# A change to a kernel

A Trainium2 kernel in Tile for eight cores. Each change is traced through the code before it is run; then its result is given, and at the end why.

## The inputs

From the reference program:

~~~python
kernel_name = 'mk_xattn_seq_d1_seqx_r4_04629a'
~~~

The reference program's inputs, by name, type and shape, before any split over the cores:

~~~text
x: bfloat16 [4, 1024, 256]
ctx_1024: bfloat16 [4, 77, 256]
L0_xattn_sa_ln_g: bfloat16 [256]
L0_xattn_sa_ln_b: bfloat16 [256]
L0_xattn_sa_in_w: bfloat16 [768, 256]
L0_xattn_sa_in_b: bfloat16 [768]
L0_xattn_sa_out_w: bfloat16 [256, 256]
L0_xattn_sa_out_b: bfloat16 [256]
L0_xattn_ca_q_ln_g: bfloat16 [256]
L0_xattn_ca_q_ln_b: bfloat16 [256]
L0_xattn_ca_kv_ln_g: bfloat16 [256]
L0_xattn_ca_kv_ln_b: bfloat16 [256]
L0_xattn_ca_in_w: bfloat16 [768, 256]
L0_xattn_ca_in_b: bfloat16 [768]
L0_xattn_ca_out_w: bfloat16 [256, 256]
L0_xattn_ca_out_b: bfloat16 [256]
L0_xattn_moe_ln_g: bfloat16 [256]
L0_xattn_moe_ln_b: bfloat16 [256]
L0_xattn_router_w: bfloat16 [8, 256]
L0_xattn_router_b: bfloat16 [8]
L0_xattn_e_fc1_w: bfloat16 [8, 1024, 256]
L0_xattn_e_fc1_b: bfloat16 [8, 1024]
L0_xattn_e_fc2_w: bfloat16 [8, 256, 1024]
L0_xattn_e_fc2_b: bfloat16 [8, 256]
~~~

## The kernel

This version passes the check below.

~~~python
import concourse.bass as bass
import concourse.tile as tile
from concourse import mybir
from concourse.libnrt import PhysicalAddress, get_dma_mask_from_physical, logical_to_physical_core_id
from concourse.masks import make_identity
BF = mybir.dt.bfloat16
F32 = mybir.dt.float32
U32 = mybir.dt.uint32
I32 = mybir.dt.int32
F16 = mybir.dt.float16
ACT = mybir.ActivationFunctionType
ALU = mybir.AluOpType
AX = mybir.AxisListType
P = 128
D = 256
S = 1024
OWN = 512
H = 16
NE = 8
FF = 1024
KC = 77
BLK = 64
NBLK = 24
NPAIR = NBLK // 2
SLOTS = BLK * NBLK
SAFE = 1e18
PRE = "L0_xattn_"
def input_shard_spec():
    b = ("core_a", "core_b")
    return {"x": (b, None, None), "ctx_1024": (b, None, None)}
def kernel(tc, ins, outs):
    nc = tc.nc
    w = {k[len(PRE):]: v for k, v in ins.items() if k.startswith(PRE)}
    with (
        tc.sbuf_pool(name="const", bufs=1) as cp,
        tc.sbuf_pool(name="work", bufs=2) as wp,
        tc.psum_pool(name="psum", bufs=1) as pp,
    ):
        Kernel(nc, tc, ins, w, outs[0], cp, wp, pp).run()
class SaUnit:
    def __init__(self, k, t, hq, kc):
        self.k, self.t, self.hq, self.kc = k, t, hq, kc
    def scores(self):
        k, kc = self.k, self.kc
        self.sc = k.big()
        for b in range(2):
            k.nc.tensor.matmul(self.sc[:, b, :].rearrange("p (h q) -> p h q", h=4), k.kT[:, self.hq, kc * P:(kc + 1) * P],
                               k.qM[:, self.hq, 4 * b:4 * b + 4, self.t * P:(self.t + 1) * P], start=True, stop=True)
    def exp(self):
        self.ex = self.k.wp.tile([P, 2, 512], BF, name="ex", tag="ex", bufs=4)
        self.k.nc.scalar.activation(self.ex[:], self.sc[:], ACT.Exp, scale=0.25)
    def av(self):
        k, kc, hq = self.k, self.kc, self.hq
        e = self.ex[:].rearrange("p a b -> p (a b)")
        if kc == 0:
            k.sa_acc = k.acc((P, 8, 32))
            k.nc.tensor.matmul(k.sa_acc[:].rearrange("p a b -> p (a b)"), k.zero[:, 0:P], k.zero[:, 0:256], start=True, stop=False)
        for h in range(8):
            k.nc.tensor.matmul(k.sa_acc[:, h, 0:17], e[:, h * P:(h + 1) * P], k.V[:, kc, hq * 8 + h, :], start=False, stop=kc == 7 and h == 7)
        if kc == 7:
            k.normalize(0, self.t, hq, k.sa_acc, k.a_tok)
            if hq == 1:
                k.side.append(k.chain(self.t))
class CaUnit:
    def __init__(self, k, t, hq, q2T):
        self.k, self.t, self.hq, self.q2T, self.done = k, t, hq, q2T, False
    def scores(self):
        k = self.k
        self.sc = k.big()
        f = self.sc[:].rearrange("p a b -> p (a b)")
        for h in range(8):
            k.nc.tensor.matmul(f[:KC, h * P:(h + 1) * P], k.k2M[:, self.hq, h, :], self.q2T[:, self.hq, :], start=True, stop=True)
    def exp(self):
        self.ex = self.k.wp.tile([P, 2, 512], BF, name="ex", tag="ex", bufs=4)
        self.k.nc.scalar.activation(self.ex[:KC], self.sc[:KC], ACT.Exp, scale=0.25)
    def av(self):
        k = self.k
        acc = k.misc((P, 8, 32))
        e = self.ex[:].rearrange("p a b -> p (a b)")
        for h in range(8):
            k.nc.tensor.matmul(acc[:, h, 0:17], e[:KC, h * P:(h + 1) * P], k.V2[:KC, self.hq * 8 + h, :], start=True, stop=True)
        k.normalize(1, self.t, self.hq, acc, k.a2_tok)
        self.done = True
class Kernel:
    def __init__(self, nc, tc, ins, w, out, cp, wp, pp):
        self.nc, self.tc, self.ins, self.w, self.out = nc, tc, ins, w, out
        self.cp, self.wp, self.pp = cp, wp, pp
        self.halves = pp.tile([P, 2, 256], F32, name="halves")
        self.turn = 0
        self.consts = {}
        self.accs = pp.tile([P, 2, 256], F32, name="accs")
        self.acc_turn = 0
    def big(self, shape=(P, 2, 512), dt=F32):
        return self.pp.tile(list(shape), dt, name="big", tag="big", bufs=3)
    def acc(self, shape=(P, 256)):
        self.acc_turn = 1 - self.acc_turn
        a = self.accs[:, self.acc_turn, :]
        if len(shape) == 3:
            a = a.rearrange("p (a b) -> p a b", a=shape[1])
        return a
    def misc(self, shape=(P, 256), dt=F32):
        self.turn = 1 - self.turn
        a = self.halves[:, self.turn, :]
        n = 1
        for d in shape[1:]:
            n *= d
        if dt != F32:
            a = a.bitcast(dt)
        a = a[0:shape[0], 0:n]
        if len(shape) == 3:
            a = a.rearrange("p (a b) -> p a b", a=shape[1])
        return a
    def const(self, shape, dt, name):
        if name not in self.consts:
            self.consts[name] = self.cp.tile(list(shape), dt, name=name)
        return self.consts[name]
    def run(self):
        self.load()
        E = mybir.EngineType
        with self.tc.manual_schedule(engines={E.PE, E.Activation, E.DVE, E.Pool}):
            self.start()
            self.prepare()
            self.attention()
            self.moe()
            safe = self.values()
            with self.tc.If(safe == 0, preferred_fallthrough_block=False):
                self.exact()
            self.gather()
    def load(self):
        nc, w = self.nc, self.w
        const = self.const
        ctx = self.ins["ctx_1024"]
        early = self.early = const([P, 3, 2048], BF, "early")
        self.xs = early[:, 0, :].rearrange("p (t d) -> p t d", t=8)
        self.vecE = const([3, D], BF, "vecE")
        self.vecL = const([7, D], BF, "vecL")
        self.wT = {nm: const([P, 2, 3 * D], BF, f"{nm}_wT") for nm in ("sa", "ca")}
        self.woT = {nm: const([P, 2, D], BF, f"{nm}_woT") for nm in ("sa", "ca")}
        self.bc = {}
        for nm in ("sa", "ca"):
            self.bc[nm, "v"] = const([P, D], BF, f"{nm}_vb")
            self.bc[nm, "o"] = const([P, D], BF, f"{nm}_ob")
        self.rb = const([P, NE], BF, "rb")
        self.rw = const([NE, D], BF, "rw")
        self.b1 = const([P, FF], BF, "b1")
        nc.gpsimd.memset(self.b1[:], 0.0)
        self.own = const([P, 2], F32, "own")
        nc.gpsimd.memset(self.own[:], 30000.0)
        self.b2 = const([NE, D], BF, "b2")
        self.cx = const([P, D], BF, "cx")
        self.w1T = const([P, NE, 2, FF], BF, "w1T")
        self.w2T = const([P, NE, 8, D], BF, "w2T")
        for i, k in enumerate(("sa_ln_g", "sa_ln_b")):
            nc.scalar.dma_start(out=self.vecE[i:i + 1, :], in_=w[k][:].unsqueeze(0))
        nc.scalar.dma_start(out=self.vecE[2:3, :], in_=w["sa_in_b"][0:256].unsqueeze(0))
        nc.scalar.preload_act_table_set("natural_log_exp_and_others")
        dma = nc.sync.dma_start
        self.load_x()
        nc.sync.dma_start_transpose(self.wT["sa"][:], w["sa_in_w"][:, :])
        dma(out=self.bc["sa", "v"][:], in_=w["sa_in_b"][512:768].partition_broadcast(P))
        dma(out=self.cx[:KC, :], in_=ctx[0, :, :])
        for i, k in enumerate(("ca_q_ln_g", "ca_q_ln_b", "ca_kv_ln_g", "ca_kv_ln_b", "moe_ln_g", "moe_ln_b")):
            dma(out=self.vecL[i:i + 1, :], in_=w[k][:].unsqueeze(0))
        dma(out=self.vecL[6:7, :], in_=w["ca_in_b"][0:256].unsqueeze(0))
        nc.sync.dma_start_transpose(self.wT["ca"][:], w["ca_in_w"][:, :])
        dma(out=self.bc["ca", "v"][:], in_=w["ca_in_b"][512:768].partition_broadcast(P))
        dma(out=self.bc["sa", "o"][:], in_=w["sa_out_b"][:].partition_broadcast(P))
        dma(out=self.bc["ca", "o"][:], in_=w["ca_out_b"][:].partition_broadcast(P))
        nc.sync.dma_start_transpose(self.woT["sa"][:], w["sa_out_w"][:, :])
        nc.sync.dma_start_transpose(self.woT["ca"][:], w["ca_out_w"][:, :])
        dma(out=self.rb[:], in_=w["router_b"][:].partition_broadcast(P))
        dma(out=self.rw[:], in_=w["router_w"][:, :])
        dma(out=self.b1[0:NE, :], in_=w["e_fc1_b"][:, :])
        dma(out=self.b2[:], in_=w["e_fc2_b"][:, :])
        for e in range(NE):
            nc.sync.dma_start_transpose(self.w1T[:, e], w["e_fc1_w"][e, :, :])
            nc.sync.dma_start_transpose(self.w2T[:, e], w["e_fc2_w"][e, :, :])
    def load_x(self):
        for hf in range(2):
            self.nc.sync.dma_start(out=self.xs[:, hf * 4:(hf + 1) * 4, :], in_=self.ins["x"][0, hf * 512:(hf + 1) * 512, :].rearrange("(p t) d -> p t d", p=P))
    def start(self):
        nc, const = self.nc, self.const
        pid = nc.partition_id()
        self.half = half = pid % 2
        self.ident = const([P, P], BF, "ident")
        make_identity(nc, self.ident[:])
        self.eps = const([P, 1], F32, "eps")
        nc.gpsimd.memset(self.eps[:], 1e-5)
        self.neghalf = const([P, 1], F32, "neghalf")
        nc.gpsimd.memset(self.neghalf[:], -0.5)
        self.mask = const([P, 8], F32, "mask")
        nc.gpsimd.memset(self.mask[:], 1.0)
        nc.gpsimd.affine_select(out=self.mask[:], in_=self.mask[:], pattern=[[-16, 8]], compare_op=ALU.is_ge, fill=0.0, base=0, channel_multiplier=1)
        nc.gpsimd.affine_select(out=self.mask[:], in_=self.mask[:], pattern=[[16, 8]], compare_op=ALU.is_ge, fill=0.0, base=15, channel_multiplier=-1)
        self.V = const([P, 8, H, 17], BF, "V")
        nc.gpsimd.memset(self.V[:, :, :, 16:17], 1.0)
        self.iota8 = const([P, NE], F32, "iota8")
        nc.gpsimd.iota(self.iota8[:], [[1, NE]], base=0, channel_multiplier=0, allow_small_or_imprecise_dtypes=True)
        self.iotaS = const([P, SLOTS], F16, "iotaS")
        nc.gpsimd.iota(self.iotaS[:], [[1, SLOTS]], base=0, channel_multiplier=0, allow_small_or_imprecise_dtypes=True)
        self.ones = const([P, P], BF, "ones")
        nc.gpsimd.memset(self.ones[:], 1.0)
        self.upper = const([P, P], BF, "upper")
        nc.gpsimd.affine_select(out=self.upper[:], in_=self.ones[:], pattern=[[1, P]], compare_op=ALU.is_ge, fill=0.0, base=-1, channel_multiplier=-1)
        self.prefix = const([NE, 2, NE], BF, "prefix")
        nc.gpsimd.memset(self.prefix[:], float(BLK))
        nc.gpsimd.affine_select(out=self.prefix[:, 0, :], in_=self.prefix[:, 0, :], pattern=[[1, NE]], compare_op=ALU.is_ge, fill=0.0, base=-1, channel_multiplier=-1)
        nc.gpsimd.affine_select(out=self.prefix[:, 1, :], in_=self.prefix[:, 1, :], pattern=[[1, NE]], compare_op=ALU.is_ge, fill=0.0, base=0, channel_multiplier=-1)
        self.iotaB = const([NE, NBLK], F32, "iotaB")
        nc.gpsimd.iota(self.iotaB[:], [[BLK, NBLK]], base=0, channel_multiplier=0, allow_small_or_imprecise_dtypes=True)
        self.iotaP = const([P, NPAIR], F32, "iotaP")
        nc.gpsimd.iota(self.iotaP[:], [[P, NPAIR]], base=0, channel_multiplier=1, allow_small_or_imprecise_dtypes=True)
        self.V2 = const([P, H, 17], BF, "V2")
        nc.gpsimd.memset(self.V2[:, :, 16:17], 1.0)
        self.zero = const([P, 512], BF, "zero")
        nc.vector.memset(self.zero[:], 0.0)
    def prepare(self):
        nc, const, half = self.nc, self.const, self.half
        xh = self.early[:, 1, :].rearrange("p (t d) -> p t d", t=8)
        nst = const([P, 8, 2], F32, "nst")
        mv = const([P, 8, 2], F32, "mv0")
        rs = const([P, 8], F32, "rs0")
        junk = const([P, D], F32, "junk")
        hT = self.hT = self.early[:, 2, :].rearrange("p (c s) -> p c s", c=2)
        lnE = self.lnE = const([P, 2, 3], F32, "lnE")
        self.kT = const([P, 2, S], BF, "kT")
        self.qc = const([P, 2, OWN], BF, "qc")
        self.qM = const([P, 2, 8, OWN], BF, "qM")
        warm = self.big()
        for i in range(10):
            nc.tensor.matmul(warm[:, i % 2, :], self.zero[:, 0:P], self.zero[:], start=True, stop=True)
        def act_stats(t):
            nc.scalar.activation(junk[:], self.xs[:, t, :], ACT.Identity, scale=-1.0 / D, accum_out=nst[:, t, 0:1])
            nc.scalar.activation(junk[:], self.xs[:, t, :], ACT.Square, bias=nst[:, t, 0:1], accum_out=nst[:, t, 1:2])
        def xhat(t):
            if t < 6:
                nc.vector.tensor_scalar(xh[:, t, :], self.xs[:, t, :], mv[:, t, 0:1], rs[:, t:t + 1], ALU.subtract, ALU.mult)
            else:
                nc.vector.tensor_scalar(xh[:, t, :], self.xs[:, t, :], nst[:, t, 0:1], rs[:, t:t + 1], ALU.add, ALU.mult)
        def tr_half(hf):
            ps = self.big((P, 2, 512), BF)
            for t in range(4):
                for dc in range(2):
                    nc.tensor.transpose(ps[:, dc, t * P:(t + 1) * P], xh[:, hf * 4 + t, dc * P:(dc + 1) * P], self.ident[:])
            return ps
        def evac_half(hf, ps):
            dst = hT[:, :, hf * 512:(hf + 1) * 512]
            nc.vector.tensor_scalar(dst[:, 0], ps[:, 0, :], lnE[:, 0, 0:1], lnE[:, 0, 1:2], ALU.mult, ALU.add)
            nc.scalar.activation(dst[:, 1], ps[:, 1, :], ACT.Identity, scale=lnE[:, 1, 0:1], bias=lnE[:, 1, 1:2])
        act_stats(6)
        self.stats_many([self.xs[:, t, :] for t in range(4)], [mv[:, t, :] for t in range(4)])
        self.rstd(rs[:, 0:4], mv[:, 0:4, 1])
        act_stats(7)
        ps = self.misc((P, 2, 4), BF)
        for dc in range(2):
            nc.tensor.transpose(ps[:, dc, 0:3], self.vecE[:, dc * P:(dc + 1) * P], self.ident[:3, :3])
        self.stats_many([self.xs[:, t, :] for t in (4, 5)], [mv[:, t, :] for t in (4, 5)])
        self.rstd(rs[:, 4:6], mv[:, 4:6, 1])
        self.rstd(rs[:, 6:8], nst[:, 6:8, 1], scale=1.0 / D)
        for t in range(4):
            xhat(t)
        nc.vector.tensor_copy(lnE[:], ps[:, :, 0:3])
        p0 = tr_half(0)
        xhat(4)
        xhat(5)
        evac_half(0, p0)
        xhat(6)
        xhat(7)
        p1 = tr_half(1)
        evac_half(1, p1)
        k0 = self.k_mm(0, 0, self.big())
        self.q_proj(0, 0, 256)
        k1 = self.k_mm(0, 1, self.big())
        nc.scalar.activation(self.kT[:, 0, 0:512], k0[:, 0, :], ACT.Copy)
        self.q_mask(0, 0, 256, range(0, 6))
        for h in range(6, 8):
            nc.scalar.activation(self.qM[:, 0, h, 0:256], self.qc[:, 0, 0:256], ACT.Copy, scale=self.mask[:, h:h + 1])
        nc.vector.tensor_copy(self.kT[:, 0, 512:1024], k1[:, 0, :])
        self.xbo = const([P, 4, D], F32, "xbo")
        for t in range(4):
            nc.gpsimd.tensor_tensor(self.xbo[:, t, :], self.xs[:, bass.ds(half * 4 + t, 1), :].rearrange("p a d -> p (a d)"), self.bc["sa", "o"][:], ALU.add)
    def stats_many(self, xs, mvs):
        sts = []
        for xa in xs:
            st = self.wp.tile([P, 6], F32, name="st", tag="st", bufs=8)
            self.nc.vector.bn_stats(st[:], xa)
            sts.append(st)
        for st, mv in zip(sts, mvs):
            self.nc.vector.bn_aggr(mv, st[:])
    def stats(self, xa, mv, p=P):
        st = self.wp.tile([P, 6], F32, name="st", tag="st", bufs=8)
        self.nc.vector.bn_stats(st[:p], xa)
        self.nc.vector.bn_aggr(mv, st[:p])
    def rstd(self, r, var, scale=1.0, p=P):
        self.nc.scalar.activation(r, var, ACT.Ln, bias=self.eps[:p, 0:1], scale=scale)
        self.nc.scalar.activation(r, r, ACT.Exp, scale=-0.5)
    def k_mm(self, g, hf, ps):
        for dc in range(2):
            self.nc.tensor.matmul(ps[:, 0, :], self.wT["sa"][:, dc, D + g * P:D + (g + 1) * P], self.hT[:, dc, hf * 512:(hf + 1) * 512], start=dc == 0, stop=dc == 1)
        return ps
    def k_proj(self, g, c0):
        ps = self.misc()
        for dc in range(2):
            self.nc.tensor.matmul(ps[:], self.wT["sa"][:, dc, D + g * P:D + (g + 1) * P], self.hT[:, dc, c0:c0 + 256], start=dc == 0, stop=dc == 1)
        self.nc.vector.tensor_copy(self.kT[:, g, c0:c0 + 256], ps[:])
    def q_proj(self, g, c0, n):
        nc = self.nc
        ps = self.misc()
        for dc in range(2):
            nc.tensor.matmul(ps[:, :n], self.wT["sa"][:, dc, g * P:(g + 1) * P], self.hT[:, dc, bass.ds(self.half * OWN + c0, n)], start=dc == 0, stop=dc == 1)
        nc.vector.tensor_scalar(self.qc[:, g, c0:c0 + n], ps[:, :n], self.lnE[:, g, 2:3], None, ALU.add)
    def q_mask(self, g, c0, n, heads, eng=None):
        for h in heads:
            (eng or self.nc.vector).tensor_scalar(self.qM[:, g, h, c0:c0 + n], self.qc[:, g, c0:c0 + n], self.mask[:, h:h + 1], None, ALU.mult)
    def v_proj(self, kt):
        nc = self.nc
        ps = self.misc()
        for dc in range(2):
            nc.tensor.matmul(ps[:, :D], self.hT[:, dc, kt * P:(kt + 1) * P], self.wT["sa"][:, dc, 2 * D:3 * D], start=dc == 0, stop=dc == 1)
        nc.vector.tensor_tensor(self.V[:, kt, :, 0:16], ps[:, :D].rearrange("p (h r) -> p h r", r=16),
                                self.bc["sa", "v"][:].rearrange("p (h r) -> p h r", r=16), ALU.add)
    def background(self):
        nc, const = self.nc, self.const
        for kt in range(2, 8):
            yield lambda: self.v_proj(kt)
        for c0 in range(0, S, 256):
            yield lambda: self.k_proj(1, c0)
        yield lambda: self.q_proj(1, 0, 256)
        yield lambda: self.q_mask(1, 0, 256, range(4))
        yield lambda: self.q_mask(1, 0, 256, range(4, 8))
        for g in range(2):
            yield lambda: self.q_proj(g, 256, 256)
            for hh in range(4):
                yield lambda: self.q_mask(g, 256, 256, range(2 * hh, 2 * hh + 2))
        self.lnL = const([P, 2, 7], F32, "lnL")
        def vecs():
            ps = self.misc((P, 2, 8), BF)
            for dc in range(2):
                nc.tensor.transpose(ps[:, dc, 0:7], self.vecL[:, dc * P:(dc + 1) * P], self.ident[:7, :7])
            nc.vector.tensor_copy(self.lnL[:], ps[:, :, 0:7])
        yield vecs
        ch = const([P, D], BF, "ch")
        cT = const([P, 2, KC], BF, "cT")
        cmv = const([P, 2], F32, "cmv")
        crs = const([P, 1], F32, "crs")
        yield lambda: self.stats(self.cx[:KC, :], cmv[:KC, :], KC)
        yield None
        yield None
        def ctx_x():
            self.rstd(crs[:KC], cmv[:KC, 1:2], p=KC)
            nc.vector.tensor_scalar(ch[:KC, :], self.cx[:KC, :], cmv[:KC, 0:1], crs[:KC, 0:1], ALU.subtract, ALU.mult)
        yield ctx_x
        def ctx_t():
            ps = self.misc((P, 2, KC + 3), BF)
            for dc in range(2):
                nc.tensor.transpose(ps[:, dc, :KC], ch[:KC, dc * P:(dc + 1) * P], self.ident[:KC, :KC])
            for dc in range(2):
                nc.vector.tensor_scalar(cT[:, dc, :], ps[:, dc, :KC], self.lnL[:, dc, 2:3], self.lnL[:, dc, 3:4], ALU.mult, ALU.add)
        yield ctx_t
        kc2 = const([P, 2, KC], BF, "kc2")
        self.k2M = const([P, 2, 8, KC], BF, "k2M")
        def ctx_k():
            ps = self.misc((P, 2, 128))
            for g in range(2):
                for dc in range(2):
                    nc.tensor.matmul(ps[:, g, :KC], self.wT["ca"][:, dc, D + g * P:D + (g + 1) * P], cT[:, dc, :], start=dc == 0, stop=dc == 1)
            nc.vector.tensor_copy(kc2[:], ps[:, :, :KC])
        yield ctx_k
        def ctx_v():
            ps = self.misc()
            for dc in range(2):
                nc.tensor.matmul(ps[:KC, :D], cT[:, dc, :], self.wT["ca"][:, dc, 2 * D:3 * D], start=dc == 0, stop=dc == 1)
            nc.vector.tensor_tensor(self.V2[:KC, :, 0:16], ps[:KC, :D].rearrange("p (h r) -> p h r", r=16),
                                    self.bc["ca", "v"][:KC, :].rearrange("p (h r) -> p h r", r=16), ALU.add)
        yield ctx_v
        def k2mask(g):
            for h in range(8):
                nc.gpsimd.tensor_scalar(self.k2M[:, g, h, :], kc2[:, g, :], self.mask[:, h:h + 1], None, ALU.mult)
        yield lambda: k2mask(0)
        yield lambda: k2mask(1)
        self.rwT = const([P, 2, NE], BF, "rwT")
        def small():
            ps = self.misc((P, 128), BF)
            for dc in range(2):
                nc.tensor.transpose(ps[:, dc * NE:(dc + 1) * NE], self.rw[:, dc * P:(dc + 1) * P], self.ident[:NE, :NE])
            nc.vector.tensor_copy(self.rwT[:], ps[:, 0:2 * NE].rearrange("p (c e) -> p c e", c=2))
        yield small
    def attention(self):
        nc, const = self.nc, self.const
        self.x2 = self.xbo
        self.x2o = const([P, 4, D], F32, "x2o")
        self.x3 = self.x2o
        self.h3T = const([P, 2, OWN], BF, "h3T")
        self.a_tok = const([P, 4, H, 16], BF, "a_tok")
        self.a2_tok = const([P, 4, H, 16], BF, "a2_tok")
        self.gate = const([P, 4, NE], BF, "gate")
        self.pick = const([P, 2, 4, NE], F32, "pick")
        self.A = const([P, 4, NE], BF, "A")
        self.rank = const([P, 4, NE], F32, "rank")
        self.xm = const([P, 4, D], BF, "xm")
        self.dr = const([P, 2, 2, 4, H], F32, "dr")
        self.den, self.rcp = self.dr[:, 0], self.dr[:, 1]
        order = ((0, 0), (1, 0), (0, 1), (1, 1), (2, 0), (2, 1), (3, 0), (3, 1))
        self.stream = [SaUnit(self, t, hq, kc) for t, hq in order for kc in range(8)]
        self.stream.reverse()
        self.urgent = []
        self.side = [self.background()]
        self.fifo = []
        for i in range(3):
            self.issue()
            if i < 2:
                self.v_proj(i)
        while self.fifo or self.side:
            if self.fifo:
                u = self.fifo.pop(0)
                u.exp()
                self.issue()
                u.av()
            for g in list(self.side):
                step = next(g, self)
                if step is self:
                    self.side.remove(g)
                elif step is not None:
                    step()
            if not self.fifo:
                self.issue()
    def issue(self):
        if self.urgent:
            u = self.urgent.pop(0)
        elif self.stream:
            u = self.stream.pop()
        else:
            return
        u.scores()
        self.fifo.append(u)
    def normalize(self, which, t, hq, acc, dst):
        nc = self.nc
        den = self.den[:, which, t, hq * 8:hq * 8 + 8]
        rcp = self.rcp[:, which, t, hq * 8:hq * 8 + 8]
        nc.vector.reciprocal(rcp, acc[:, :, 16])
        nc.vector.tensor_tensor(dst[:, t, hq * 8:hq * 8 + 8, :], acc[:, :, 0:16], rcp.unsqueeze(2).broadcast_to([P, 8, 16]), ALU.mult)
        nc.vector.tensor_copy(den, acc[:, :, 16])
    def chain(self, t, exact=False):
        nc, wp = self.nc, self.wp
        st = {}
        q0 = t * P
        def tr(src):
            ps = self.misc((P, 2, P), BF)
            for dc in range(2):
                nc.tensor.transpose(ps[:, dc, :], src[:, dc * P:(dc + 1) * P], self.ident[:])
            st["ps"] = ps
        def tr_a(src):
            tr(src[:, t].rearrange("p h r -> p (h r)"))
            aT = wp.tile([P, 2, P], BF, name="aT", tag="aT", bufs=2)
            nc.vector.tensor_copy(aT[:], st["ps"][:])
            st["aT"] = aT
        def outp(nm, res, dst):
            ps = self.misc((P, D))
            for dc in range(2):
                nc.tensor.matmul(ps[:], st["aT"][:, dc, :], self.woT[nm][:, dc, :], start=dc == 0, stop=dc == 1)
            nc.vector.tensor_tensor(dst[:, t, :], ps[:], res[:, t, :], ALU.add)
            mv = wp.tile([P, 2], F32, name="mv", tag="mv", bufs=2)
            self.stats(dst[:, t, :], mv[:])
            st["mv"] = mv
        def xhat(src):
            r = wp.tile([P, 1], F32, name="rstd", tag="rstd", bufs=2)
            nc.gpsimd.tensor_tensor(r[:], st["mv"][:, 1:2], self.eps[:], ALU.add)
            nc.gpsimd.tensor_tensor(r[:], r[:], self.neghalf[:], ALU.pow)
            xh = self.xm[:, t, :]
            nc.vector.tensor_scalar(xh, src[:, t, :], st["mv"][:, 0:1], r[:], ALU.subtract, ALU.mult)
            st["xh"] = xh
        def tr_h(dst, i):
            tr(st["xh"])
            for dc in range(2):
                nc.vector.tensor_scalar(dst(dc), st["ps"][:, dc, :], self.lnL[:, dc, i:i + 1], self.lnL[:, dc, i + 1:i + 2], ALU.mult, ALU.add)
        yield None
        yield lambda: tr_a(self.a_tok)
        yield lambda: outp("sa", self.xbo, self.x2)
        yield None
        yield None
        yield lambda: xhat(self.x2)
        nc.gpsimd.tensor_tensor(self.x2o[:, t, :], self.x2[:, t, :], self.bc["ca", "o"][:], ALU.add)
        h2T = wp.tile([P, 2, P], BF, name="h2T", tag="h2T", bufs=2)
        yield lambda: tr_h(lambda dc: h2T[:, dc, :], 0)
        q2T = wp.tile([P, 2, P], BF, name="q2T", tag="q2T", bufs=2)
        def q2p():
            ps = self.misc((P, 2, P))
            for g in range(2):
                for dc in range(2):
                    nc.tensor.matmul(ps[:, g, :], self.wT["ca"][:, dc, g * P:(g + 1) * P], h2T[:, dc, :], start=dc == 0, stop=dc == 1)
            for g in range(2):
                nc.vector.tensor_scalar(q2T[:, g, :], ps[:, g, :], self.lnL[:, g, 6:7], None, ALU.add)
        yield q2p
        yield None
        if exact:
            yield lambda: self.exact_ca(t, q2T)
        else:
            us = [CaUnit(self, t, hq, q2T) for hq in range(2)]
            self.urgent += us
            while not us[1].done:
                yield None
            yield None
        yield lambda: tr_a(self.a2_tok)
        yield lambda: outp("ca", self.x2o, self.x3)
        yield None
        yield None
        yield lambda: xhat(self.x3)
        if t == 3 and not exact:
            yield self.check
        yield lambda: tr_h(lambda dc: self.h3T[:, dc, q0:q0 + P], 4)
        lg = wp.tile([P, NE], F32, name="lg", tag="lg", bufs=2)
        mx = wp.tile([P, 8], F32, name="mx", tag="mx", bufs=2)
        ix = wp.tile([P, 8], U32, name="ix", tag="ix", bufs=2)
        ixf = wp.tile([P, 2], F32, name="ixf", tag="ixf", bufs=2)
        d = wp.tile([P, 4], F32, name="dd", tag="dd", bufs=2)
        g1 = wp.tile([P, NE], F32, name="g1", tag="g1", bufs=2)
        def logits():
            ps = self.misc()
            for dc in range(2):
                nc.tensor.matmul(ps[:, :NE], self.h3T[:, dc, t * P:(t + 1) * P], self.rwT[:, dc, :], start=dc == 0, stop=dc == 1)
            nc.vector.tensor_tensor(lg[:], ps[:, :NE], self.rb[:], ALU.add)
            nc.vector.max_with_indices(mx[:], ix[:], lg[:])
            nc.vector.tensor_copy(ixf[:], ix[:, 0:2])
            nc.vector.tensor_tensor(d[:, 0:1], mx[:, 1:2], mx[:, 0:1], ALU.subtract)
            for k in range(2):
                nc.vector.tensor_scalar(self.pick[:, k, t, :], self.iota8[:], ixf[:, k:k + 1], None, ALU.is_equal)
            nc.vector.tensor_tensor(self.A[:, t, :], self.pick[:, 0, t, :], self.pick[:, 1, t, :], ALU.add)
        yield logits
        yield None
        yield None
        def gates():
            nc.scalar.activation(d[:, 1:2], d[:, 0:1], ACT.Exp)
            ps = self.misc((P, NE))
            nc.tensor.matmul(ps[:], self.upper[:], self.A[:, t, :], start=True, stop=t == 0)
            for k in range(t):
                nc.tensor.matmul(ps[:], self.ones[:], self.A[:, k, :], start=False, stop=k == t - 1)
            nc.vector.tensor_copy(self.rank[:, t, :], ps[:])
            nc.vector.tensor_scalar(d[:, 2:3], d[:, 1:2], 1.0, None, ALU.add)
            nc.vector.reciprocal(d[:, 2:3], d[:, 2:3])
            nc.vector.tensor_tensor(d[:, 3:4], d[:, 1:2], d[:, 2:3], ALU.mult)
            nc.vector.tensor_scalar(g1[:], self.pick[:, 0, t, :], d[:, 2:3], None, ALU.mult)
            nc.vector.scalar_tensor_tensor(self.gate[:, t, :], self.pick[:, 1, t, :], d[:, 3:4], g1[:], ALU.mult, ALU.add)
        yield gates
    def check(self):
        nc, const = self.nc, self.const
        tot = const([P, 1], F32, "tot")
        totb = const([P, 1], BF, "totb")
        self.safe = const([1, 1], I32, "safe")
        nc.vector.tensor_reduce(tot[:], self.dr[:].rearrange("p a b c d -> p (a b c d)"), axis=AX.X, op=ALU.add)
        nc.vector.tensor_copy(totb[:], tot[:])
        ps = self.misc((1, 1))
        nc.tensor.matmul(ps, totb[:], self.ones[:, 0:1], start=True, stop=True)
        nc.vector.tensor_scalar(self.safe[:], ps, SAFE, None, ALU.is_le)
    def values(self):
        E = mybir.EngineType
        return self.nc.values_load(self.safe[0:1, 0:1], engines=(E.PE, E.Activation, E.DVE, E.Pool, E.SP), min_val=0, max_val=1,
                                   skip_runtime_bounds_check_because="the result of a comparison")
    def exact(self):
        nc = self.nc
        nc.scalar.preload_act_table_set("natural_log_exp_and_others")
        self.load_x()
        self.prepare()
        for kt in range(2):
            self.v_proj(kt)
        for step in self.background():
            if step is not None:
                step()
        for t in range(4):
            for hq in range(2):
                acc = self.acc((P, 8, 32))
                for h in range(8):
                    ps = self.big()
                    for b in range(2):
                        nc.tensor.matmul(ps[:, b, :], self.qM[:, hq, h, t * P:(t + 1) * P], self.kT[:, hq, b * 512:(b + 1) * 512], start=True, stop=True)
                    ex = self.row_exp(ps[:].rearrange("p a b -> p (a b)"), S)
                    exT = self.columns(ex, 8, P)
                    for kc in range(8):
                        nc.tensor.matmul(acc[:, h, 0:17], exT[:, kc, :], self.V[:, kc, hq * 8 + h, :], start=kc == 0, stop=kc == 7)
                self.normalize(0, t, hq, acc, self.a_tok)
            for step in self.chain(t, exact=True):
                if step is not None:
                    step()
        self.moe()
    def exact_ca(self, t, q2T):
        nc = self.nc
        for hq in range(2):
            acc = self.acc((P, 8, 32))
            for h in range(8):
                ps = self.big((P, KC))
                nc.tensor.matmul(ps[:], q2T[:, hq, :], self.k2M[:, hq, h, :], start=True, stop=True)
                exT = self.columns(self.row_exp(ps[:], KC), 1, KC)
                nc.tensor.matmul(acc[:, h, 0:17], exT[:KC, 0, :], self.V2[:KC, hq * 8 + h, :], start=True, stop=True)
            self.normalize(1, t, hq, acc, self.a2_tok)
    def row_exp(self, sc, n):
        nc, wp = self.nc, self.wp
        m = wp.tile([P, 2], F32, name="rowmax", tag="rowmax", bufs=2)
        nc.vector.tensor_reduce(m[:, 0:1], sc, axis=AX.X, op=ALU.max)
        nc.vector.tensor_scalar(m[:, 1:2], m[:, 0:1], -0.25, None, ALU.mult)
        ex = wp.tile([P, S], BF, name="ex", tag="ex", bufs=4)
        nc.scalar.activation(ex[:, 0:n], sc, ACT.Exp, scale=0.25, bias=m[:, 1:2])
        return ex
    def columns(self, ex, k, n):
        nc = self.nc
        ps = self.big((P, 8, P), BF)
        for i in range(k):
            nc.tensor.transpose(ps[:n, i, :], ex[:, i * n:(i + 1) * n], self.ident[:])
        exT = self.wp.tile([P, 8, P], BF, name="ex", tag="ex", bufs=4)
        nc.vector.tensor_copy(exT[:n, 0:k, :], ps[:n, 0:k, :])
        return exT
    def moe(self):
        nc, const, wp = self.nc, self.const, self.wp
        nc.scalar.preload_act_table_set("gelu_and_others")
        hot = const([P, NBLK], BF, "hot")
        lo = const([P, NBLK], F32, "hotlo")
        cnt = self.misc((NE, 1))
        for t in range(4):
            nc.tensor.matmul(cnt, self.A[:, t, :], self.ones[:, 0:1], start=t == 0, stop=t == 3)
        cn = const([NE, 1], F32, "cn")
        nc.vector.tensor_copy(cn[:], cnt)
        more = const([NE, NBLK], F32, "more")
        nc.vector.tensor_scalar(more[:], self.iotaB[:], cn[:], None, ALU.is_lt)
        nb = const([NE, 1], F32, "nb")
        nc.vector.tensor_reduce(nb[:], more[:], axis=AX.X, op=ALU.add)
        nbb = const([NE, 1], BF, "nbb")
        nc.vector.tensor_copy(nbb[:], nb[:])
        pre = const([NE, 2, NE], BF, "pre")
        nc.vector.tensor_scalar(pre[:], self.prefix[:], nb[:], None, ALU.mult)
        ps = self.misc((P, 2, NE))
        nc.tensor.matmul(ps.rearrange("p a b -> p (a b)"), self.ones[0:NE, :], pre[:].rearrange("p a b -> p (a b)"), start=True, stop=True)
        ps2 = self.misc((NE, 2))
        for i in range(2):
            nc.tensor.matmul(ps2[:, i:i + 1], self.prefix[:, i, :], nbb[:], start=True, stop=True)
        lim = const([P, 2, NE], F32, "lim")
        nc.vector.tensor_copy(lim[:], ps)
        nc.vector.tensor_tensor(self.rank[:], self.rank[:], lim[:, 0:1, :].broadcast_to([P, 4, NE]), ALU.add)
        sel = const([P, 2, 4, NE], F32, "sel")
        nc.vector.tensor_tensor(sel[:], self.pick[:], self.rank[:].unsqueeze(1).broadcast_to([P, 2, 4, NE]), ALU.mult)
        slot = const([P, 2, 4], F32, "slot")
        nc.vector.tensor_reduce(slot[:], sel[:], axis=AX.X, op=ALU.add)
        disp = self.qM[:].rearrange("p a b c -> p (a b c)")[:, 0:4 * SLOTS].rearrange("p (t s) -> p t s", t=4)
        comb = self.early[:].rearrange("p a b -> p (a b)").rearrange("p (n t k) -> p n t k", n=NPAIR, t=4)
        xd = const([P, 2, SLOTS], BF, "xd")
        spare = self.qM[:].rearrange("p a b c -> p (a b c)")[:, 4 * SLOTS:]
        def onehot(g, t):
            cs = slice(g * 512, (g + 1) * 512)
            nc.vector.tensor_scalar(disp[:, t, cs], self.iotaS[:, cs], slot[:, 0, t:t + 1], None, ALU.is_equal)
            nc.vector.scalar_tensor_tensor(disp[:, t, cs], self.iotaS[:, cs], slot[:, 1, t:t + 1], disp[:, t, cs], ALU.is_equal, ALU.add)
            nc.sync.dma_start_transpose(comb[:, 4 * g:4 * g + 4, t, :], disp[:, t, cs])
        def dispatch(g):
            cs = slice(g * 512, (g + 1) * 512)
            ps = self.big()
            for dc in range(2):
                for t in range(4):
                    nc.tensor.matmul(ps[:, dc, :], self.xm[:, t, dc * P:(dc + 1) * P], disp[:, t, cs], start=t == 0, stop=t == 3)
            nc.vector.tensor_scalar(xd[:, 0, cs], ps[:, 0, :], self.lnL[:, 0, 4:5], self.lnL[:, 0, 5:6], ALU.mult, ALU.add)
            nc.scalar.activation(xd[:, 1, cs], ps[:, 1, :], ACT.Identity, scale=self.lnL[:, 1, 4:5], bias=self.lnL[:, 1, 5:6])
        y = self.big((P, 2, 2, 256))
        gT = spare[0:NE, SLOTS:SLOTS + OWN]
        w1s, w2s, h1 = {}, {}, {}
        def stage(b):
            w1s[b] = wp.tile([P, 2, FF], BF, name="w1s", tag="w1s", bufs=3)
            w2s[b] = wp.tile([P, 8, D], BF, name="w2s", tag="w2s", bufs=5)
            src = self.w1T[:, bass.ds(ex[b], 1), :, :].rearrange("p a c f -> p (a c) f")
            if b < 2:
                nc.sync.dma_start(out=w1s[b][:], in_=src)
            else:
                nc.vector.tensor_copy(w1s[b][:], src)
            src = self.w2T[:, bass.ds(ex[b], 1), :, :].rearrange("p a c f -> p (a c) f")
            if b % 2:
                nc.sync.dma_start(out=w2s[b][:], in_=src)
            elif b % 4 or b == 0:
                nc.scalar.activation(w2s[b][:], src, ACT.Copy)
            else:
                nc.vector.tensor_copy(w2s[b][:], src)
        for i in range(14):
            nc.tensor.matmul(y[:, i % 2].rearrange("p a b -> p (a b)"), self.zero[:, 0:P], self.zero[:], start=True, stop=i < 12)
        onehot(0, 0)
        past = const([1, NBLK, NE], F32, "past")
        nc.vector.tensor_tensor(past[:], self.iotaB[0:1, :].unsqueeze(2).broadcast_to([1, NBLK, NE]), lim[0:1, 1:2, :].broadcast_to([1, NBLK, NE]), ALU.is_ge)
        be = const([1, NBLK], F32, "be")
        nc.vector.tensor_reduce(be[:], past[:], axis=AX.X, op=ALU.add)
        bei = const([1, NBLK], I32, "bei")
        nc.vector.tensor_scalar(bei[:], be[:], float(NE - 1), None, ALU.min)
        E = mybir.EngineType
        _, ex = nc.values_load_multi_w_load_instructions(bei[0:1, :], engines=(E.DVE, E.Activation, E.SP), min_val=0, max_val=NE - 1,
            skip_runtime_bounds_check_because="a count of comparisons, clamped to NE - 1 above")
        stage(0)
        stage(1)
        for t in range(1, 4):
            onehot(0, t)
        nc.vector.tensor_copy(self.own[0:NE, :], ps2)
        blk0 = self.iotaS[:].rearrange("p (b s) -> p b s", s=BLK)[:, :, 0]
        nc.vector.tensor_scalar(lo[:], blk0, self.own[:, 0:1], None, ALU.is_ge)
        nc.vector.scalar_tensor_tensor(hot[:], blk0, self.own[:, 1:2], lo[:], ALU.is_lt, ALU.mult)
        def fc1(j):
            pb = self.big((P, 8, 2, BLK))
            b = 2 * j
            two = hot[:, b:b + 2].unsqueeze(2).broadcast_to([P, 2, BLK])
            for c in range(8):
                nc.tensor.matmul(pb[:, c], self.b1[:, c * P:(c + 1) * P], two, start=True, stop=False)
                for k in range(2):
                    for dc in range(2):
                        nc.tensor.matmul(pb[:, c, k, :], w1s[b + k][:, dc, c * P:(c + 1) * P], xd[:, dc, (b + k) * BLK:(b + k + 1) * BLK], start=False, stop=k == 1 and dc == 1)
            h1[j] = wp.tile([P, 8, 2, BLK], BF, name="h1", tag="h1", bufs=3)
            nc.scalar.activation(h1[j][:], pb[:], ACT.Gelu)
        def gates(g):
            for b in range(4 * g, 4 * g + 4):
                for t in range(4):
                    nc.tensor.matmul(gps[:, b, :], disp[:, t, b * P:(b + 1) * P], self.gate[:, t, :], start=t == 0, stop=t == 3)
            cs = slice(4 * g, 4 * g + 4)
            nc.vector.tensor_tensor(under[:, cs, :], gps[:, cs, :], mine[:, cs, :], ALU.mult)
            nc.vector.tensor_reduce(gsl[:, cs], under[:, cs, :], axis=AX.X, op=ALU.add)
        def fc2(j):
            ps = self.acc((P, D))
            for c in range(8):
                for k in range(2):
                    nc.tensor.matmul(ps[64 * k:64 * k + 64, :], h1[j][:, c, k, :], w2s[2 * j + k][:, c, :], start=c == 0, stop=c == 7, tile_position=(0, 64 * k))
            eo = wp.tile([P, D], BF, name="eo", tag="eo", bufs=4)
            nc.vector.tensor_scalar(eo[:], ps[:], gsl[:, j:j + 1], None, ALU.mult)
            return eo
        def combine(j, eo):
            for t in range(4):
                nc.tensor.matmul(y[:, t // 2, t % 2, :], comb[:, j, t, :], eo[:], start=False, stop=j == NPAIR - 1 and t % 2 == 1)
        dispatch(0)
        gps = self.misc((P, NPAIR, NE))
        mine = const([P, NPAIR, NE], F32, "mine")
        under = const([P, NPAIR, NE], F32, "under")
        ip = self.iotaP[:].unsqueeze(2).broadcast_to([P, NPAIR, NE])
        nc.vector.tensor_tensor(mine[:], ip, lim[:, 0:1, :].broadcast_to([P, NPAIR, NE]), ALU.is_ge)
        nc.vector.tensor_tensor(under[:], ip, lim[:, 1:2, :].broadcast_to([P, NPAIR, NE]), ALU.is_lt)
        nc.vector.tensor_tensor(mine[:], mine[:], under[:], ALU.mult)
        gsl = const([P, NPAIR], F32, "gsl")
        eos = {}
        for j in range(NPAIR):
            fc1(j)
            if j == 0:
                ps3 = self.misc((NE, OWN), BF)
                for t in range(4):
                    nc.tensor.transpose(ps3[:, t * P:(t + 1) * P], self.gate[:, t, :], self.ident[:])
                nc.vector.tensor_copy(gT, ps3)
                for t in range(4):
                    nc.tensor.matmul(y[:, t // 2, t % 2, :], gT[:, t * P:(t + 1) * P], self.b2[:], start=False, stop=False)
                gates(0)
            if j + 1 < NPAIR:
                stage(2 * j + 2)
                stage(2 * j + 3)
            g, r = j // 4, j % 4
            if g < 2:
                for t in ((0, 1), (2,), (3,), ())[r]:
                    onehot(g + 1, t)
                if r == 3:
                    dispatch(g + 1)
                    gates(g + 1)
            if j > 0:
                eos[j - 1] = fc2(j - 1)
            if j > 1:
                combine(j - 2, eos[j - 2])
        eos[NPAIR - 1] = fc2(NPAIR - 1)
        combine(NPAIR - 2, eos[NPAIR - 2])
        combine(NPAIR - 1, eos[NPAIR - 1])
        self.yb = const([P, 4, D], BF, "yb")
        for t in range(4):
            nc.vector.tensor_tensor(self.yb[:, t, :], y[:, t // 2, t % 2, :], self.x3[:, t, :], ALU.add)
    def gather(self):
        nc, tc = self.nc, self.tc
        every = self.w1T[:].rearrange("p e c f -> p e (c f)")[:, :, 0:1024]
        rows = self.out.rearrange("b s d -> (b s) d").rearrange("(r p t) d -> p r (t d)", p=P, t=4)
        nc.sync.dma_start(out=rows[:, 0], in_=self.yb[:].rearrange("p t d -> p (t d)"))
        with tc.collective(replica_groups=[list(range(8))], shared_outs=[every], sems=2) as cc:
            for arm in tc.SwitchCoreId([mybir.EngineType.Pool]):
                rank = arm.logical % 8
                base = arm.logical - rank
                def phys(r):
                    return logical_to_physical_core_id(base + r, arm.node_id_4)
                if rank:
                    root = PhysicalAddress.from_phys(phys(0), node_id=arm.node_id_4)
                    for c in range(2):
                        cc.remote_dma(every[:, rank, c * 512:(c + 1) * 512], self.yb[:, 2 * c:2 * c + 2, :].rearrange("p t d -> p (t d)"),
                                      remote_sem=cc.sems[c], pid=root.pnc, routing_id=root.rid,
                                      dma_engine_mask=get_dma_mask_from_physical(phys(rank), phys(0)))
                else:
                    cc.wait_entry_barrier(synchronizes=[])
                    engines = sum(get_dma_mask_from_physical(phys(r), phys(0)).bit_count() for r in range(1, 8))
                    for c in range(2):
                        cc.wait_inc(cc.sems[c], engines, acquire=[every[:, :, c * 512:(c + 1) * 512]])
        for c in range(2):
            for r in (1, 3, 5, 7):
                n = min(2, 8 - r)
                nc.sync.dma_start(out=rows[:, r:r + n, c * 512:(c + 1) * 512], in_=every[:, r:r + n, c * 512:(c + 1) * 512])
~~~

## The check

Each version is built for the chip and then run in the instruction-level simulator with its race detector on. The run must end, and the outputs must be finite and agree with the reference within bounds. A version can fail by a data race, a semaphore race, a deadlock, NaN or inf, wrong values, a read of memory that it has not written, or a refusal by the build. The simulator fills memory that was never written with NaN and refuses most reads of bytes that still belong to an earlier tile. Tile gives a tile its slot at its first write; tiles of one tag take their slots in the order in which the code first writes them, while other ready work may be reordered; a deadlock over slots is found when the kernel is built. The race detector takes semaphore waits and drains, with what follows from them, as order. Queue order serves between TensorE's matmuls and transposes, except in the row-tile case below; on another engine it does not order a compute instruction's write after an earlier compute instruction's read, whatever the distance. It also counts as data races, when nothing orders them, two engines on one PSUM bank and 32-partition quadrant, reads included; two matmuls from different row tiles of one tiling mode into one bank and quadrant; and two Pool instructions in which different Q7 cores both read or both write the same 16 partitions, the cores being counted from each operand's start partition. A wait on an engine's compute instruction covers its earlier compute instructions. Most reads of SBUF or PSUM bytes last written under another tensor's name are refused, padding included.

## Change 1, to the kernel above

~~~diff
--- before.py
+++ after.py
@@ -121,7 +121,7 @@
             self.start()
             self.prepare()
             self.attention()
-            self.moe()
+            self.moe(check=True)
             safe = self.values()
             with self.tc.If(safe == 0, preferred_fallthrough_block=False):
                 self.exact()
@@ -373,11 +373,11 @@
             nc.vector.tensor_tensor(self.V2[:KC, :, 0:16], ps[:KC, :D].rearrange("p (h r) -> p h r", r=16),
                                     self.bc["ca", "v"][:KC, :].rearrange("p (h r) -> p h r", r=16), ALU.add)
         yield ctx_v
-        def k2mask(g):
-            for h in range(8):
-                nc.gpsimd.tensor_scalar(self.k2M[:, g, h, :], kc2[:, g, :], self.mask[:, h:h + 1], None, ALU.mult)
-        yield lambda: k2mask(0)
-        yield lambda: k2mask(1)
+        def k2mask(g, heads):
+            for h in heads:
+                nc.vector.tensor_scalar(self.k2M[:, g, h, :], kc2[:, g, :], self.mask[:, h:h + 1], None, ALU.mult)
+        for g in range(2):
+            yield lambda: k2mask(g, range(8))
         self.rwT = const([P, 2, NE], BF, "rwT")
         def small():
             ps = self.misc((P, 128), BF)
@@ -398,8 +398,7 @@
         self.A = const([P, 4, NE], BF, "A")
         self.rank = const([P, 4, NE], F32, "rank")
         self.xm = const([P, 4, D], BF, "xm")
-        self.dr = const([P, 2, 2, 4, H], F32, "dr")
-        self.den, self.rcp = self.dr[:, 0], self.dr[:, 1]
+        self.rcp = const([P, 2, 4, H], F32, "rcp")
         order = ((0, 0), (1, 0), (0, 1), (1, 1), (2, 0), (2, 1), (3, 0), (3, 1))
         self.stream = [SaUnit(self, t, hq, kc) for t, hq in order for kc in range(8)]
         self.stream.reverse()
@@ -435,11 +434,9 @@
         self.fifo.append(u)
     def normalize(self, which, t, hq, acc, dst):
         nc = self.nc
-        den = self.den[:, which, t, hq * 8:hq * 8 + 8]
         rcp = self.rcp[:, which, t, hq * 8:hq * 8 + 8]
         nc.vector.reciprocal(rcp, acc[:, :, 16])
         nc.vector.tensor_tensor(dst[:, t, hq * 8:hq * 8 + 8, :], acc[:, :, 0:16], rcp.unsqueeze(2).broadcast_to([P, 8, 16]), ALU.mult)
-        nc.vector.tensor_copy(den, acc[:, :, 16])
     def chain(self, t, exact=False):
         nc, wp = self.nc, self.wp
         st = {}
@@ -505,8 +502,6 @@
         yield None
         yield None
         yield lambda: xhat(self.x3)
-        if t == 3 and not exact:
-            yield self.check
         yield lambda: tr_h(lambda dc: self.h3T[:, dc, q0:q0 + P], 4)
         lg = wp.tile([P, NE], F32, name="lg", tag="lg", bufs=2)
         mx = wp.tile([P, 8], F32, name="mx", tag="mx", bufs=2)
@@ -543,14 +538,17 @@
         yield gates
     def check(self):
         nc, const = self.nc, self.const
-        tot = const([P, 1], F32, "tot")
-        totb = const([P, 1], BF, "totb")
+        tot = const([P, 3], F32, "tot")
+        ok = const([P, 1], BF, "ok")
         self.safe = const([1, 1], I32, "safe")
-        nc.vector.tensor_reduce(tot[:], self.dr[:].rearrange("p a b c d -> p (a b c d)"), axis=AX.X, op=ALU.add)
-        nc.vector.tensor_copy(totb[:], tot[:])
+        r = self.rcp[:].rearrange("p b c d -> p (b c d)")
+        nc.vector.tensor_reduce(tot[:, 0:1], r, axis=AX.X, op=ALU.add)
+        nc.vector.tensor_reduce(tot[:, 1:2], r, axis=AX.X, op=ALU.min)
+        nc.vector.tensor_scalar(tot[:, 2:3], tot[:, 0:1], SAFE, None, ALU.is_le)
+        nc.vector.scalar_tensor_tensor(ok[:], tot[:, 1:2], 1e-18, tot[:, 2:3], ALU.is_ge, ALU.mult)
         ps = self.misc((1, 1))
-        nc.tensor.matmul(ps, totb[:], self.ones[:, 0:1], start=True, stop=True)
-        nc.vector.tensor_scalar(self.safe[:], ps, SAFE, None, ALU.is_le)
+        nc.tensor.matmul(ps, ok[:], self.ones[:, 0:1], start=True, stop=True)
+        nc.vector.tensor_scalar(self.safe[:], ps, P - 0.5, None, ALU.is_ge)
     def values(self):
         E = mybir.EngineType
         return self.nc.values_load(self.safe[0:1, 0:1], engines=(E.PE, E.Activation, E.DVE, E.Pool, E.SP), min_val=0, max_val=1,
@@ -607,7 +605,7 @@
         exT = self.wp.tile([P, 8, P], BF, name="ex", tag="ex", bufs=4)
         nc.vector.tensor_copy(exT[:n, 0:k, :], ps[:n, 0:k, :])
         return exT
-    def moe(self):
+    def moe(self, check=False):
         nc, const, wp = self.nc, self.const, self.wp
         nc.scalar.preload_act_table_set("gelu_and_others")
         hot = const([P, NBLK], BF, "hot")
@@ -731,6 +729,8 @@
         nc.vector.tensor_tensor(mine[:], mine[:], under[:], ALU.mult)
         gsl = const([P, NPAIR], F32, "gsl")
         eos = {}
+        if check:
+            self.check()
         for j in range(NPAIR):
             fc1(j)
             if j == 0:
~~~

### Trace

1. The hunks, in order.
- `run`: the first `moe` call gets `check=True`; `exact` still calls `self.moe()`.
- `background`: `k2mask` moves from GpSimd to VectorE, yielded from `for g in range(2)`; touches `k2M`, `kc2`, `mask`.
- `attention`: `dr` [P,2,2,4,H] is replaced by a const tile `rcp` [P,2,4,H].
- `normalize`: the `den` copy out of `acc` goes.
- `chain`: `yield self.check` at `t == 3` goes.
- `check`: `tot` becomes [P,3], new `ok` [P,1] bf16, two reduces of `rcp`, new tests; still one `self.misc((1, 1))`.
- `moe`: takes `check` and calls `self.check()` after `gps = self.misc((P, NPAIR, NE))`, before the `j` loop. Touches `halves` and `self.turn`.

2. Does the `k2mask` lambda see the right `g`? `attention` does `step = next(g, self)` and calls `step()` at once, while the generator is paused at the yield. So `g` is 0, then 1; `exact` runs each step as it is yielded too. The operands are SBUF, with a fp32 pointer scalar, the same form as `q_mask` on VectorE. `kc2` is written earlier by `ctx_k`. The count of yields stays two, so the timing of `k2M` against the `CaUnit`s is unchanged.

3. Is all of `rcp` written before `check` reads it? `normalize(0, ...)` runs for t 0..3, hq 0..1 in `SaUnit.av`; `normalize(1, ...)` for the same in `CaUnit.av`. `attention` loops until `fifo` and `side` are empty, so 2×4×16 = 128 columns are all written under the name `rcp` before `moe` starts. `tot[:, 0:1]`, `[:, 1:2]`, `[:, 2:3]` are each written before their reads. `ok` holds 0 or 1, exact in bf16; 128 ones sum to 128 ≥ 127.5, so `safe` is 1 for ordinary inputs and `exact` is skipped. `self.safe` exists by the time `values()` runs.

4. Waits that go with the removed `den` copy: it was the last VectorE read of `acc`. The `tensor_tensor` before it also reads `acc`, so the next matmul into that region still has a VectorE read to wait on.

5. The `misc` rotation. `halves` is [P,2,256] fp32, 2 KiB per partition, one bank. Each call flips `self.turn`. Removing the check from `chain` only flips the parity at the start of `moe`; every use in `attention` is consumed inside its own step. Call the half of the first `moe` call X and the other Y.
- Passing code: `cnt` X, `ps` Y, `ps2` X, `gps` Y, `ps3` (j = 0) X. `fc2` uses `self.acc`, not `misc`. So `gps` keeps Y for the whole loop.
- After the change: `cnt` X, `ps` Y, `ps2` X, `gps` Y, check's `ps` X, `ps3` Y.
`ps3` and `gps` now lie in the same half of the same tile.

6. Does check's write to X harm `ps2`? `nc.vector.tensor_copy(self.own[0:NE, :], ps2)` is traced before `dispatch(0)`, so before `check`. Both lie in the tile `halves`, and the matmul is made to wait on that read. No loss here.

7. Bytes in Y. `ps3 = self.misc((NE, OWN), BF)`: partitions 0..7, 512 bf16 = 1024 bytes, all of Y. `gps` is [P,12,8] fp32 = 96 columns, 384 bytes of Y, all 128 partitions. They overlap on partitions 0..7, bytes 0..383. Is live `gps` data overwritten, or `ps3` before it is read? Order at j = 0:
- four `nc.tensor.transpose(ps3[:, t * P:(t + 1) * P], self.gate[:, t, :], ...)`;
- `nc.vector.tensor_copy(gT, ps3)`, the only read of `ps3`;
- four matmuls into `y` from `gT` and `b2`;
- `gates(0)`, the first write of `gps`.
Nothing writes `gps` between its `misc` call and `gates(0)`. So the transposes destroy nothing live. The `gates(0)` matmuls overwrite `ps3` bytes after the copy: the write-after-read is on one tile, and the matmuls reading `gT` before them already wait for that copy, with matmuls completing in program order as the Trainium skill's "TensorE: Matmul & The Clock Gate" states. `ps3` is never touched again, as `if j == 0:` guards it.

8. Do stale `ps3` bytes or written-bits leak into the `gates` sums? The Trainium skill's "PSUM — Partial Sum Buffer" states that a first matmul clears the bits of the whole bank on the quadrants it writes and overwrites its own output. In `gates(g)`, each `b` begins with `start=t == 0`, writes 128 partitions × 8 columns, then adds t = 1, 2, 3. For g = 0: b = 0 columns 0..7, b = 3 columns 24..31. For g = 1 (j = 3): columns 32..63. For g = 2 (j = 7): columns 64..95. Each group closes before the next opens, and the read `gps[:, cs, :]` takes only the columns just written. The bf16 leftovers in columns 32..95 are overwritten, not added to.

9. Does check's matmul clear bits of an open group? It has `start=True`, one partition, so it clears the `halves` bank on quadrant 0. No group is open there: `cnt`, `ps`, `ps2` are closed and `gps` is unwritten. The open group of `y` sits in a `big` tile, other banks. The later `ps3` transposes come after `tensor_scalar(self.safe[:], ps, ...)` in the trace; they are in the other half but the same bank and quadrant, and Tile serialises same-bank pairs of two engines within the tensor `halves`.

10. Row tiles into the `halves` bank. Check's matmul has K = 128, M = 1, N = 1, starting at partition 0, the shape it had before. Its new TensorE neighbours into that bank are the `ps2` matmuls (K = 8, from partition 0) before and the transposes (K = 128, from partition 0) after. All start at row 0, so no two different row tiles meet in the bank.

11. New operands. `tensor_reduce` with `ALU.min` reads and writes fp32 SBUF. `scalar_tensor_tensor(ok[:], tot[:, 1:2], 1e-18, tot[:, 2:3], ...)` has both inputs at partition 0, an immediate scalar and no accumulation into bf16. The final `tensor_scalar` has one PSUM input and an I32 SBUF output. Consecutive VectorE reads of `tot` after its writes get Tile's semaphores. SBUF shrinks: `rcp` 512 bytes against 1024 for `dr`.

12. The `exact` branch: `moe()` has no check, so `gps` and `ps3` fall in different halves. It rewrites `rcp` through `normalize` and refers to no removed name.

13. Weighing. The riskiest new access is `ps3` landing on the half that holds `gps`. It is closed by the order at j = 0: `nc.vector.tensor_copy(gT, ps3)` comes before `gates(0)`, the first write of `gps`, and `start=t == 0` overwrites the leftovers. A smaller risk remains in a builder check on the new VectorE forms, for which the printed lines show no breach. The forecast is that the version passes.

Verdict before the run: it passes the check (chance of passing: 88 in 100).

### Result

The version passed the check.

## Why change 1 passed

A near version read memory that it had not written, or went out of bounds:

~~~text
concourse.bass_interp.WorkerFailure: Worker process crashed during simulation: 1 (exit code 1), 2 (exit code 1), 3 (exit code 1), 4 (exit code 1), 5 (exit code 1), 6 (exit code 1), 7 (exit code 1), 8 (exit code 1)
Worker 1 raised RuntimeError: Attempt to read data for sbuf tensor k2M_838 (id: 105) accessed memory that's uninitialized
(The other workers' errors are in this exception's `raised`, and on stderr.)
~~~

From that version to this one:

~~~diff
--- before.py
+++ after.py
@@ -378,6 +378,5 @@
                 nc.vector.tensor_scalar(self.k2M[:, g, h, :], kc2[:, g, :], self.mask[:, h:h + 1], None, ALU.mult)
         for g in range(2):
-            for hh in range(0, 8, 4):
-                yield lambda: k2mask(g, range(hh, hh + 4))
+            yield lambda: k2mask(g, range(8))
         self.rwT = const([P, 2, NE], BF, "rwT")
         def small():
~~~

The rule comes from the code: `attention` takes one `background` step per loop trip, and `k2M` must be written in trace order before `CaUnit.scores` reads it. A read traced first does not wait for a later write.

Counted by hand, not run: 31 yields precede `k2mask`. With `yield lambda: k2mask(g, range(8))`, `g` = 0 is written on trip 32 and `g` = 1 on trip 33. `chain(0)` joins `side` on trip 24, spends nine yields on trips 24 to 32, and runs `self.urgent += us` on trip 33. `issue()` then traces the scores for `hq` = 0 on trip 34 and `hq` = 1 on trip 35, ahead of that trip's side steps. Both writes come first, each with one trip to spare.

The near version's `for hh in range(0, 8, 4)` makes four steps, trips 32 to 35. Heads 4 to 7 of `g` = 1 are written at the end of trip 35, after the matmuls on `k.k2M[:, self.hq, h, :]` for `hq` = 1. The message names `k2M_838` as uninitialized but not the reader. The code leaves only these matmuls: the one other reader of `k2M`, `exact_ca`, is traced after every `background` step.

The other tight place is `ps3` sharing a half with `gps`. `nc.vector.tensor_copy(gT, ps3)` precedes `gates(0)`, whose `start=t == 0` overwrites.

On a chip. No chip run of this version is shown, and a pass in the simulator leaves that open.

The trace in hindsight. Step 2 decided it: "The count of yields stays two". It did not count the trips, so it missed that the margin is one trip, and step 13 ranked `ps3` as riskiest while the near version broke on `k2M`. The rotation in step 5 and the sizes in steps 7, 8 and 11 (1024 and 384 bytes, columns 0..95, 512 against 1024 bytes) recount correctly. Step 3's "`safe` is 1 for ordinary inputs" was a guess: the input values are not printed, and the result does not say whether `exact` ran. The pass settles step 13's doubt about the build accepting the new VectorE forms, and shows no race reported on `halves`.

To carry over. When a kernel interleaves generators one step per loop trip, and a change splits, adds or moves a yield, count the trip on which each buffer is written against the trip on which another generator first traces its read. Likewise recount a rotating PSUM allocator such as `misc` when a call to it moves.
